# A change to a kernel

A Trainium2 kernel in raw Bass. Each change is traced through the code before it is run; then its result is given, and at the end why.

## The inputs

From the reference program:

~~~python
kernel_name = 'mk_decoder_postln_d1_seqx_r4_5eb078'
~~~

The reference program's inputs, by name, type and shape:

~~~text
x: float32 [4, 1024, 256]
ctx_1024: float32 [4, 154, 256]
L0_attn_omega: float32 [1, 1, 512]
L0_attn_Win: float32 [1024, 256]
L0_attn_Wl: float32 [512, 512]
L0_attn_bl: float32 [512]
L0_attn_Wv: float32 [512, 512]
L0_attn_bv: float32 [512]
L0_attn_Wout: float32 [256, 512]
L0_ffn_w_freq_real: float32 [256, 256]
L0_ffn_w_freq_imag: float32 [256, 256]
L0_ffn_bias: float32 [256]
~~~

## The kernel

This version passes the check below. Parts that the changes do not touch are left out, as marked.

~~~python
import math
from contextlib import ExitStack
import concourse.bass as bass
from concourse import mybir
ALU = mybir.AluOpType
ACT = mybir.ActivationFunctionType
AX = mybir.AxisListType
F32 = mybir.dt.float32
BF16 = mybir.dt.bfloat16
I32 = mybir.dt.int32
P = 128
B, T, D = 4, 1024, 256
DI = 512
KD = D // P
CT = DI // P
L = 32
NCH = 4
GT = L * NCH
NG = T // GT
CB = CT * B
SEG = NCH * CB
# ... lines 22 to 27 left out
def recurrence_block(nc, dram, HG, cst):
    with ExitStack() as ctx:
        def sb(name, shape, dt=F32):
            return ctx.enter_context(nc.sbuf_tensor(name, shape, dt))
        def sem(name):
            return ctx.enter_context(nc.semaphore(name))
        bank = [ctx.enter_context(nc.psum_tensor(f"bank{i}", [P, 512], F32)) for i in range(8)]
        PJ = bank[0:4]
        GR, TI, CQ, CP = bank[4:8]
        win_t = sb("win_t", [P, KD, 2 * DI])
        wc = sb("wc", [P, 2, KD, DI])
        bias = cst["bias"]
        tri = cst["tri"]
        xT = sb("xT", [P, 2, KD, B, GT])
        lam = [sb(f"lam{i}", [P, SEG, L1]) for i in range(2)]
        S = sb("S", [P, SEG, L1])
# ... lines 44 to 47 left out
        keep = sb("keep", [P, CB, L1])
        sz = sb("sz", [P, 2, NTOK])
        E = sb("E", [P, CB, L1])
        H = [sb(f"H{i}", [P, CB, L1]) for i in range(2)]
        gm = sb("gm", [P, NCH, 2, L])
        vc = sb("vc", [P, NCH, 2])
        negc = [sb(f"negc{i}", [P, NCH]) for i in range(2)]
        w = [sb(f"w{i}", [P, NCH]) for i in range(2)]
        N = sb("N", [P, NCH, L])
        Tm = sb("Tm", [P, NCH, L])
        St = sb("St", [P, NCH, L])
# ... lines 59 to 64 stand in the diff
        HGf = HG[:, :, :, :].rearrange("p c b t -> p (c b t)")
        wlv = HGf[:, 0:2 * CT * DI].rearrange("p (w i j) -> p w i j", w=2, i=CT)
        win_x = HGf[:, 2 * CT * DI:2 * CT * DI + CT * D].rearrange("p (i d) -> p i d", i=CT)
        ld = {k: sem("ld_" + k) for k in ("w", "small", "x0", "x1")}
        s_const, s_wc, s_wce, s_slope = sem("s_const"), sem("s_wc"), sem("s_wce"), sem("s_slope")
        pe = {k: sem("pe_" + k) for k in "lzvx"}
        ev = {k: sem("ev_" + k) for k in "lvxz"}
        act_sz = sem("act_sz")
        s_fix = sem("s_fix")
        s_scan, s_gex, s_lam, s_ginv = sem("s_scan"), sem("s_gex"), sem("s_lam"), sem("s_ginv")
        s_u, s_kb, s_nb, s_a, s_rng = sem("s_u"), sem("s_kb"), sem("s_nb"), sem("s_a"), sem("s_rng")
        pe_gram, s_t, pe_y, act_y, pe_t = sem("pe_gram"), sem("s_t"), sem("pe_y"), sem("act_y"), sem("pe_t")
        pe_q, s_qs, pe_p, s_e, s_h, s_g = sem("pe_q"), sem("s_qs"), sem("pe_p"), sem("s_e"), sem("s_h"), sem("s_g")
        xfree = sem("xfree")
        s_flag = sem("s_flag")
# ... lines 80 to 83 left out
        def _(sp_):
            sp_.dma_start(wlv, dram["wlv_t"].rearrange("w (i p) j -> p w i j", p=P)).then_inc(ld["w"], 16)
            sp_.dma_start(win_x, dram["win"][0:DI, :].rearrange("(i p) d -> p i d", p=P)).then_inc(ld["w"], 16)
            sp_.dma_start(win_t[:, :, :], dram["win_t"].rearrange("(k p) n -> p k n", p=P)).then_inc(ld["w"], 16)
            sp_.dma_start(bias[:, :, :], dram["bias"]).then_inc(ld["small"], 16)
            for k in ("tri", "eye", "quad", "last"):
                sp_.dma_start(cst[k][:], dram[k]).then_inc(ld["small"], 16)
            def load_x(g, par):
                for k in range(KD):
                    sp_.dma_start(xT[:, par, k], dram["x_t"][k][:, :, bass.ds(g * GT, GT)]).then_inc(ld[f"x{par}"], 16)
            load_x(0, 0)
            load_x(1, 1)
            with sp_.Fori(1, NG // 2) as pair:
                for par in range(2):
                    sp_.wait_ge(pe["x"], (pair * 2 + (par - 1)) * CT)
                    load_x(pair * 2 + par, par)
        def group_loop(eng, body):
            body(-1, 1, False, True, True)
            with eng.Fori(0, NG // 2 - 1) as pair:
                body(pair * 2, 0, True, True, True)
                body(pair * 2 + 1, 1, True, True, True)
            body(NG - 2, 0, True, True, False)
            body(NG - 1, 1, True, False, False)
        @block.tensor
        def _(te):
            te.wait_ge(ld["w"], 48)
            for j in range(2):
                for m in range(KD):
                    for i in range(CT):
# ... lines 113 to 132 stand in the diff
                for n in range(NCH):
                    for c in range(CT):
                        for b in range(B):
                            s = (n * CT + c) * B + b
# ... lines 137 to 147 stand in the diff
                        last = te.matmul(TI[q, L * n:L * n + L], N[q, n, :], St[q, n, :], start=True, stop=True)
# ... lines 149 to 155 stand in the diff
                        last = te.matmul(TI[q, P + L * n:P + L * n + L], Ym[q, n, :], Tm[q, n, :], start=True, stop=True)
                last.then_inc(pe_t, 1)
            def chain_q(g, par, n):
                te.wait_ge(s_h, NCH * g + n + 1)
                h0 = H[(n + 1) % 2]
                for c in range(CT):
                    for b in range(B):
                        last = te.matmul(CQ[L * b:L * b + L, 0:1], U[par][:, (n * CT + c) * B + b, :],
                                         h0[:, c * B + b, L:L1], start=(c == 0), stop=(c == CT - 1))
                last.then_inc(pe_q, 1)
            def chain_p(g, par, n):
                te.wait_ge(s_qs, NCH * g + n + 1)
# ... lines 168 to 173 stand in the diff
                project("l", 0, 0, c)
            def body(g, par, chain, do_vx, do_zl):
                nxt = 1 - par
                if chain:
                    chain_q(g, par, 0)
                if do_vx:
                    project("v", g + 1, nxt, 0)
                if chain:
                    chain_p(g, par, 0)
                if do_vx:
                    for c in range(1, CT):
                        project("v", g + 1, nxt, c)
                if chain:
                    chain_q(g, par, 1)
                if do_vx:
                    project("x", g + 1, nxt, 0)
                if chain:
                    chain_p(g, par, 1)
                if do_vx:
                    for c in range(1, CT):
                        project("x", g + 1, nxt, c)
                if chain:
                    chain_q(g, par, 2)
                if do_zl:
                    project("z", g + 2, par, 0)
                if chain:
                    chain_p(g, par, 2)
                if do_zl:
                    project("z", g + 2, par, 1)
                if do_vx:
                    gram(g + 1, nxt)
                if do_zl:
                    project("z", g + 2, par, 2)
# ... lines 207 to 215 stand in the diff
                    project("l", g + 2, par, 0)
                if chain:
                    chain_p(g, par, 3)
                for lv in range(1, len(LEVELS)):
# ... lines 220 to 228 stand in the diff
        @block.scalar
        def _(act):
            act.wait_ge(s_slope, 2)
            act.activation(sp[:, 1], sp[:, 0], ACT.Exp, scale=-1.0).then_inc(s_slope, 1)
            act.wait_ge(s_slope, 4)
            act.activation(sp[:, 3], sp[:, 2], ACT.Ln).then_inc(s_slope, 1)
            for i in range(4):
# ... lines 236 to 242 stand in the diff
                act.wait_ge(pe["z"], CT * G + c + 1)
                if not (isinstance(G, int) and G == 0 and c < 2):
                    act.wait_ge(ev["z"], CT * G + c - 1)
                act.activation(sz[:, c % 2, :], PJ[c][:, :], ACT.Sigmoid).then_inc(act_sz, 1)
            def evac_l(G, par, c):
                act.wait_ge(pe["l"], CT * G + c + 1)
                act.activation(seg(lam[par], 0, c)[:, :, :, 1:L1], bank_view(c), ACT.Sigmoid,
                               bias=bias[:, 0, c:c + 1]).then_inc(ev["l"], 1)
            def evac_y(G, lv):
                act.wait_ge(pe_y, len(LEVELS) * G + lv + 1)
                act.activation(Ym[:, :, :].rearrange("p n l -> p (n l)"), TI[:, 0:P], ACT.Copy).then_inc(act_y, 1)
# ... lines 254 to 257 left out
            def body(g, par, chain, do_vx, do_zl):
                nxt = 1 - par
                G = g + 1
                if do_vx:
                    if chain:
                        act.wait_ge(s_h, NCH * g + 1)
                    for c in range(CT):
                        act.wait_ge(pe["v"], CT * G + c + 1)
                        act.activation(seg(V[nxt], 0, c), bank_view(c), ACT.Identity,
                                       bias=bias[:, 1, c:c + 1]).then_inc(ev["v"], 1)
                    act.wait_ge(s_scan, NCH * (G + 1))
                    for c in range(CT):
                        act.activation(seg(U[nxt], 0, c), seg(S, 0, c)[:, :, :, 0:L], ACT.Exp,
                                       scale=slope[:, 0, c:c + 1]).then_inc(s_gex, 1)
                    for c in range(CT):
                        lc = seg(lam[nxt], 0, c)[:, :, :, 1:L1]
                        act.activation(lc, lc, ACT.Exp, scale=slope[:, 0, c:c + 1]).then_inc(s_lam, 1)
                    act.wait_ge(s_gex, CT * (G + 1))
                    for c in range(CT):
                        sc = seg(S, 0, c)
                        act.activation(sc, sc, ACT.Exp, scale=slope[:, 1, c:c + 1]).then_inc(s_ginv, 1)
                    for c in range(CT):
                        act.wait_ge(pe["x"], CT * G + c + 1)
                        act.activation(seg(X[nxt], 0, c), bank_view(c), ACT.Copy).then_inc(ev["x"], 1)
                if do_zl:
# ... lines 283 to 285 left out
                if do_vx:
                    evac_y(G, 0)
                if do_zl:
# ... lines 289 to 291 left out
                    evac_l(g + 2, par, 0)
                for lv in range(1, len(LEVELS)):
                    if do_vx:
                        evac_y(G, lv)
                    if do_zl:
                        evac_l(g + 2, par, lv)
# ... lines 298 to 309 stand in the diff
            dve.wait_ge(s_slope, 1)
            dve.tensor_tensor(sp[:, 0], om, sp[:, 4], ALU.max).then_inc(s_slope, 1)
            dve.wait_ge(s_slope, 3)
            dve.tensor_scalar(sp[:, 2], sp[:, 1], 1.0, None, ALU.add).then_inc(s_slope, 1)
            dve.wait_ge(s_slope, 5)
            steps = [
                lambda: dve.tensor_scalar(sp[:, 4], sp[:, 2], 1.0, None, ALU.subtract),
                lambda: dve.tensor_scalar(sp[:, 5], sp[:, 4], 0.0, None, ALU.is_equal),
                lambda: dve.tensor_tensor(sp[:, 4], sp[:, 4], sp[:, 5], ALU.add),
                lambda: dve.reciprocal(sp[:, 6], sp[:, 4]),
                lambda: dve.tensor_tensor(sp[:, 3], sp[:, 3], sp[:, 6], ALU.mult),
                lambda: dve.tensor_tensor(sp[:, 3], sp[:, 3], sp[:, 5], ALU.add),
                lambda: dve.tensor_tensor(sp[:, 3], sp[:, 3], sp[:, 1], ALU.mult),
                lambda: dve.scalar_tensor_tensor(sp[:, 7], om, 0.0, sp[:, 3], ALU.max, ALU.add),
                lambda: dve.tensor_scalar(slope[:, 0], sp[:, 7], -8.0, None, ALU.mult),
                lambda: dve.tensor_scalar(slope[:, 1], sp[:, 7], 8.0, None, ALU.mult),
# ... lines 326 to 329 left out
            def mul_z(G, c):
                dve.wait_ge(act_sz, CT * G + c + 1)
                out = HG[:, c, :, bass.ds(G * GT, GT)]
                dve.tensor_tensor(out, PJ[c][:, :].rearrange("p (b t) -> p b t", b=B),
# ... lines 334 to 336 left out
            def prefix(G, par):
                dve.wait_ge(ev["l"], CT * (G + 1))
                if isinstance(G, int) and G == 0:
                    dve.memset(lam[par][:, 0:CB, 1:2], 0.0).then_inc(s_fix, 1)
# ... lines 341 to 343 left out
                for n in range(NCH):
                    dve.tensor_tensor_scan(flat(S, n), keep[:, :, :].rearrange("p s l -> p (s l)"), flat(lam[par], n),
                                           0.0, ALU.mult, ALU.add).then_inc(s_scan, 1)
            def make_u(G, par):
                dve.wait_ge(ev["v"], CT * (G + 1))
                if isinstance(G, int) and G == 0:
                    dve.memset(V[par][:, 0:CB, 0:1], 0.0).then_inc(s_fix, 1)
                    dve.wait_ge(s_fix, 2)
                dve.wait_ge(s_gex, CT * (G + 1))
                dve.tensor_tensor(U[par][:, :, :], U[par][:, :, :], V[par][:, :, :], ALU.mult).then_inc(s_u, 1)
            def make_k(G, par):
                dve.wait_ge(s_ginv, CT * (G + 1))
                if not (isinstance(G, int) and G == 0):
# ... lines 357 to 362 stand in the diff
            def make_b(G, par):
                dve.wait_ge(ev["x"], CT * (G + 1))
                if isinstance(G, int) and G == 0:
                    dve.tensor_copy(H[1][:, :, L], X[0][:, 0:CB, 0]).then_inc(s_h, 1)
                    dve.wait_ge(s_h, 1)
                dve.scalar_tensor_tensor(X[par][:, :, :], lam[par][:, :, 1:L1], 1.0, X[par][:, :, :],
                                         ALU.subtract, ALU.mult).then_inc(s_nb, 1)
                dve.wait_ge(s_nb, G + 1)
                dve.tensor_tensor(KB[:, :, 1, :], X[par][:, :, :], S[:, :, 1:L1], ALU.mult).then_inc(s_kb, 1)
            def mask(k):
                return tri[:, k, :].unsqueeze(1).broadcast_to([P, NCH, L])
            def t_start(G, par):
# ... lines 375 to 380 left out
                dve.tensor_reduce(vc[:, :, :], gm[:, :, :, :], AX.X, ALU.add).then_inc(s_t, 1)
# ... lines 382 to 397 left out
                dve.tensor_tensor(Tm[:, :, :], Tm[:, :, :], mask(0), ALU.add).then_inc(s_t, 1)
                dve.wait_ge(s_t, base + 9)
                dve.transpose(St[:, :, :], Tm[:, :, :]).then_inc(s_t, 1)
                dve.wait_ge(s_t, base + 10)
            def level(G, par, lv):
                base = TOPS * G + TSTART + 3 * lv
                dve.wait_ge(pe_t, len(LEVELS) * G + lv + 1)
                R = TI[:, P:2 * P].rearrange("p (n l) -> p n l", n=NCH)
                dve.tensor_tensor(gm[:, :, 0, :], R, mask(3 + lv), ALU.mult).then_inc(s_t, 1)
                dve.wait_ge(s_t, base + 1)
                dve.tensor_tensor(Tm[:, :, :], Tm[:, :, :], gm[:, :, 0, :], ALU.add).then_inc(s_t, 1)
                dve.wait_ge(s_t, base + 2)
                if lv < len(LEVELS) - 1:
                    dve.transpose(St[:, :, :], Tm[:, :, :]).then_inc(s_t, 1)
                    dve.wait_ge(s_t, base + 3)
                else:
                    for b in range(B):
                        q = slice(L * b, L * b + L)
                        dve.transpose(Sd[par][q, :, b, :], Tm[q, :, :]).then_inc(s_t, 1)
                    dve.wait_ge(s_t, base + 2 + B)
            def chain(g, par, n):
# ... lines 419 to 421 left out
                dve.tensor_copy(E[:, :, 0:1], h0[:, :, L:L1]).then_inc(s_e, 1)
# ... lines 423 to 427 left out
                dve.tensor_tensor(E[:, :, 1:L1].rearrange("p (c b) l -> p c b l", c=CT),
# ... lines 429 to 431 left out
                dve.tensor_tensor(E[:, :, 1:L1], E[:, :, 1:L1], X[par][:, s0:s0 + CB, :], ALU.subtract).then_inc(s_e, 1)
                dve.wait_ge(s_e, 3 * q + 3)
                dve.tensor_tensor_scan(h1[:, :, :].rearrange("p s l -> p (s l)"), flat(lam[par], n),
                                       E[:, :, :].rearrange("p s l -> p (s l)"), 0.0, ALU.mult, ALU.add).then_inc(s_h, 1)
# ... lines 436 to 440 left out
            for c in range(CT):
                mul_z(0, c)
            def body(g, par, do_chain, do_vx, do_zl):
                nxt = 1 - par
                if do_chain:
# ... lines 446 to 459 stand in the diff
                if do_vx:
                    t_start(g + 1, nxt)
                if do_zl:
                    mul_z(g + 2, 2)
                    mul_z(g + 2, 3)
                if do_vx:
                    level(g + 1, nxt, 0)
                if do_chain:
                    chain(g, par, 3)
                if do_vx:
                    for lv in range(1, len(LEVELS)):
                        level(g + 1, nxt, lv)
# ... lines 472 to 478 left out
def general_recurrence_block(nc, dram, HG, cst):
    with ExitStack() as ctx:
        def sb(name, shape, dt=F32):
            return ctx.enter_context(nc.sbuf_tensor(name, shape, dt))
        def sem(name):
            return ctx.enter_context(nc.semaphore(name))
        bank = [ctx.enter_context(nc.psum_tensor(f"g_bank{i}", [P, 512], F32)) for i in range(8)]
        PJ, PC, SUM = bank[0:4], bank[4:6], bank[6]
        win_t = sb("g_win_t", [P, KD, 2 * DI])
        win_x = sb("g_win_x", [P, CT, D])
        wlv = sb("g_wlv", [P, 2, CT, DI])
        wc = sb("g_wc", [P, 2, KD, DI])
        xg = sb("g_x", [P, KD, B, GT])
        lam = sb("g_lam", [P, CB, GT])
# ... lines 493 to 500 left out
        s = {k: sem("g_" + k) for k in ("w", "x", "wc", "wce", "init", "pj", "sig", "ev", "lam", "evz", "fix", "nb",
# ... lines 502 to 513 left out
        def _(sp):
            def program():
                sp.dma_start(wlv[:], dram["wlv_t"].rearrange("w (i p) j -> p w i j", p=P)).then_inc(s["w"], 16)
                sp.dma_start(win_x[:], dram["win"][0:DI, :].rearrange("(i p) d -> p i d", p=P)).then_inc(s["w"], 16)
                sp.dma_start(win_t[:], dram["win_t"].rearrange("(k p) n -> p k n", p=P)).then_inc(s["w"], 16)
                def body(g, first):
                    if not first:
                        sp.wait_ge(s["pj"], 4 * CT * g)
                    for k in range(KD):
                        src = dram["x_t"][k][:, :, bass.ds(g * GT, GT)]
                        sp.dma_start(xg[:, k], src).then_inc(s["x"], 16)
                groups(sp, body)
            when_flagged(sp, program)
        @block.tensor
        def _(te):
            def program():
                te.wait_ge(s["w"], 48)
                for j in range(2):
                    for m in range(KD):
                        for i in range(CT):
                            last = te.matmul(PJ[2 * j + m][:, :], win_x[:, i, m * P:(m + 1) * P], wlv[:, j, i, :],
                                             start=(i == 0), stop=(i == CT - 1))
                        last.then_inc(s["wc"], 1)
                te.wait_ge(s["wce"], 4)
                te.wait_ge(s["init"], 2)
                def body(g, first):
                    te.wait_ge(s["x"], (g + 1) * (16 * KD))
                    if not first:
                        te.wait_ge(s["done"], g)
                    for n in range(4 * CT):
                        kind, c = n // CT, n % CT
# ... lines 545 to 550 left out
                        for k in range(KD):
                            if kind in (0, 2):
                                lhs = wc[:, kind // 2, k, c * P:(c + 1) * P]
                            else:
                                o = DI * (kind == 1) + c * P
                                lhs = win_t[:, k, o:o + P]
# ... lines 557 to 564 left out
        def _(act):
            def program():
                for i in range(4):
                    act.wait_ge(s["wc"], i + 1)
                    act.activation(wc[:, i // 2, i % 2, :], PJ[i][:, :], ACT.Copy).then_inc(s["wce"], 1)
                def body(g, first):
                    for n in range(4 * CT):
                        kind, c = n // CT, n % CT
# ... lines 573 to 575 left out
                        if kind == 0:
                            act.activation(lam[:, own, :], flat, ACT.Sigmoid, bias=cst["bias"][:, 0, c:c + 1]).then_inc(s["ev"], 1)
# ... lines 578 to 583 left out
                    for c in range(CT):
                        own = slice(c * B, c * B + B)
                        act.activation(lam[:, own, :], lam[:, own, :], ACT.Exp, scale=cst["slope"][:, 0, c:c + 1]).then_inc(s["lam"], 1)
# ... lines 587 to 589 left out
        def _(dve):
            def program():
# ... lines 592 to 594 left out
                def body(g, first):
                    for c in range(CT):
                        dve.wait_ge(s["sig"], g * CT + (c + 1))
                        hz = HG[:, c, :, bass.ds(g * GT, GT)]
                        dve.tensor_tensor(hz, hz, PJ[c][:, :].rearrange("p (b t) -> p b t", b=B), ALU.mult).then_inc(s["evz"], 1)
                    dve.wait_ge(s["evz"], (g + 1) * CT)
                    dve.wait_ge(s["ev"], (g + 1) * (3 * CT))
                    dve.wait_ge(s["lam"], (g + 1) * CT)
                    if first:
                        dve.memset(lam[:, :, 0:1], 0.0).then_inc(s["fix"], 1)
                        dve.memset(v[:, :, 0:1], 1.0).then_inc(s["fix"], 1)
                        dve.wait_ge(s["fix"], 2)
                    dve.scalar_tensor_tensor(xi[:, :, :], lam[:, :, :], 1.0, xi[:, :, :], ALU.subtract, ALU.mult).then_inc(s["nb"], 1)
                    with dve.Fori(0, GT) as t:
# ... lines 609 to 611 left out
                        lt = lam[:, :, at].rearrange("p s o -> p (s o)")
# ... lines 613 to 616 left out
                        dve.tensor_reduce(sm[:, :, :], SUM[:, 0:2 * CB].rearrange("p (two c b) -> p two b c", two=2, c=CT),
                                          AX.X, ALU.add).then_inc(s["step"], 1)
# ... lines 619 to 626 left out
                        dve.tensor_tensor(h[:, :], h[:, :], u[:, :], ALU.add).then_inc(s["step"], 1)
# ... lines 628 to 640 left out
NI = T // P
NT = B * NI
SR = 154
LANES = 32
CW = T // LANES
STEPS = SR + LANES - 1
PAD = LANES - 1
PITCH = SR + 2 * PAD
REC = CW + 1
BIG = 1e30
EPS = 1e-5
KF = KD
# ... lines 653 to 656 left out
def project_and_distance_block(nc, dram, HG, X1, Zd, cst):
    with ExitStack() as ctx:
        def sb(name, shape, dt=F32):
            return ctx.enter_context(nc.sbuf_tensor(name, shape, dt))
        def sem(name):
            return ctx.enter_context(nc.semaphore(name))
        bank = [ctx.enter_context(nc.psum_tensor(f"b_bank{i}", [P, 512], F32)) for i in range(8)]
        PO, PT, PD, PA, PB = bank[0:2], bank[2:4], bank[4:6], bank[6], bank[7]
        wout = sb("wout", [P, CT, D])
        ctxT = sb("ctxT", [P, KD, B, SR])
        sq = sb("sq", [P, KD, B, SR])
        AA = sb("AA", [P, SR])
        x1T = sb("x1T", [P, KD, B, T])
        st = sb("st", [P, 2, 6])
        mv = sb("mv", [P, NT, 2])
        sd = sb("sd", [P, NT])
        rs = sb("rs", [P, NT])
        ssq = sb("ssq", [P, NT])
        junk = sb("junk", [P, 2, D])
# ... lines 676 to 694 stand in the diff
                if i == 0:
                    te.wait_ge(ld_w, 16)
                if i >= 2:
                    te.wait_ge(s_add, i - 1)
                for c in range(CT):
                    last = te.matmul(PO[i % 2][:, 0:D], token_tile(HG[:, c], i), wout[:, c, :],
                                     start=(c == 0), stop=(c == CT - 1))
                last.then_inc(pe_o, 1)
            def turn(i):
                te.wait_ge(s_x1, i + 1)
                if i >= 2:
                    te.wait_ge(s_x1T, i - 1)
                for k in range(KD):
                    last = te.transpose(PT[i % 2][:, k * P:(k + 1) * P], X1[:, i, k * P:(k + 1) * P], cst["eye"][:, :])
                last.then_inc(pe_tr, 1)
            def norms(t):
                te.wait_ge(s_mb, t + 1)
                for b in range(B):
# ... lines 713 to 731 stand in the diff
                for b in range(B):
                    last = te.matmul(PA[L * b:L * b + L, 0:SR], ones[:, :], sq[:, k, b, :],
# ... lines 734 to 753 stand in the diff
                if 1 <= i <= NT:
                    j = i - 1
                    act.wait_ge(s_x1, j + 1)
# ... lines 757 to 775 stand in the diff
            dve.memset(Zd[:, :, 0:PAD], BIG).then_inc(s_pad, 1)
            dve.memset(Zd[:, :, PAD + SR:PITCH], BIG).then_inc(s_pad, 1)
            dve.memset(cst["eps"][:, :], EPS).then_inc(s_pad, 1)
            dve.wait_ge(ld_c, 16)
            dve.tensor_tensor(sq[:], ctxT[:], ctxT[:], ALU.mult).then_inc(s_sq, 1)
# ... lines 781 to 790 stand in the diff
                    dve.bn_stats(st[:, i % 2, :], X1[:, i, :]).then_inc(s_st, 1)
                    dve.wait_ge(s_st, i + 1)
                    dve.bn_aggr(mv[:, i, :], st[:, i % 2, :]).then_inc(s_mv, 1)
                if 1 <= i <= NT:
                    j = i - 1
                    dve.wait_ge(s_sd, j + 1)
# ... lines 797 to 799 left out
                    dve.tensor_scalar(X1[:, j, :], X1[:, j, :], mv[:, j, 0:1], rs[:, j:j + 1],
                                      ALU.subtract, ALU.mult).then_inc(s_x1, 1)
                if i >= 2 and (i - 2) % B == B - 1 and i - 2 < NT:
                    t = (i - 2) // B
                    dve.wait_ge(s_ssq, B * (t + 1))
                    if t >= 1:
# ... lines 806 to 825 stand in the diff
        def sb(name, shape, dt=F32):
            return ctx.enter_context(nc.sbuf_tensor(name, shape, dt))
        def sem(name):
            return ctx.enter_context(nc.semaphore(name))
        Dof, Rof = 0, STEPS * REC
# ... lines 831 to 837 left out
        PR = 2 * CW
        one_left = sb("one_left", [P, STEPS, PR], BF16)
        up_diag = sb("up_diag", [P, STEPS, PR], BF16)
        G = [sb(f"G{i}", [P, PR], BF16) for i in range(2)]
        Pk = Zd[:, :, :].rearrange("p j i -> p (j i)")[:, 0:STEPS * PR // 2].bitcast(BF16).rearrange("p (k m) -> p k m", m=PR)
# ... lines 843 to 850 left out
        bank = [ctx.enter_context(nc.psum_tensor(f"c_bank{i}", [P, 512], F32)) for i in range(4)]
        tb = [ctx.enter_context(nc.psum_tensor(f"c_tb{i}", [P, 8, P], BF16)) for i in range(4)]
        ld_f, ld_c = sem("c_ld_f"), sem("c_ld_c")
        s_init, s_skew, s_min, s_row, s_edge = (sem("c_" + k) for k in ("init", "skew", "min", "row", "edge"))
        s_ch, s_bw, s_g, s_back, s_path = (sem("c_" + k) for k in ("ch", "bw", "g", "back", "path"))
        s_zq, pe_z, s_pt, s_split, pe_m, s_m, s_cz = (sem("c_" + k) for k in ("zq", "pe_z", "pt", "split", "pe_m", "m", "cz"))
        block = ctx.enter_context(nc.Block())
        REM = SR - P
        @block.sync
        def _(sp):
            for i, k in enumerate(("cos", "sin", "msin")):
                sp.dma_start(trg[i][:, :, :], dram[k].rearrange("(k p) n -> p k n", p=P)).then_inc(ld_f, 16)
            for i, k in enumerate(("w_re", "w_im")):
                sp.dma_start(wri[:, i], dram[k].rearrange("(k p) n -> p k n", p=P)).then_inc(ld_f, 16)
            cr = dram["ctx"].rearrange("b s d -> s b d")
            sp.dma_start(cf[:, :, :], cr[0:P]).then_inc(ld_c, 16)
            sp.wait_ge(s_split, 5)
            sp.dma_start(cf[0:REM], cr[P:SR]).then_inc(ld_c, 16)
        @block.gpsimd
        def _(pool):
            n = 0
            for sl, rows in ((0, P), (1, REM)):
                pool.wait_ge(ld_c, 16 * (sl + 1))
# ... lines 874 to 884 left out
        def _(te):
# ... lines 886 to 906 left out
            for q in range(LANES // 8):
                if q >= 2:
                    te.wait_ge(s_pt, 2 * (q - 1))
                for j in range(8):
                    jb = 8 * q + j
# ... lines 912 to 929 left out
        def _(dve):
# ... lines 931 to 941 left out
            dve.tensor_copy(back[:, :], cst["last"][:, :]).then_inc(s_init, 1)
# ... lines 943 to 947 left out
            for k in range(STEPS):
                m = M[k % 2]
                if k >= 1:
                    dve.wait_ge(s_row, k)
                    dve.stream_shuffle(edge[:, :], R[:, k, CW:REC], shift).then_inc(s_edge, 1)
                    dve.tensor_tensor(m[:, 1:REC], R[:, k, 1:REC], R[:, k, 0:CW], ALU.min).then_inc(s_min, 1)
                    dve.wait_ge(s_edge, k)
                    dve.wait_ge(s_min, k)
                dve.tensor_tensor_scan(R[:, k + 1, :], m[:, :], Dk[:, k, :], edge[:, 0:1],
                                       ALU.min, ALU.add).then_inc(s_row, 1)
# ... lines 958 to 981 left out
            for n in range(STEPS):
# ... lines 983 to 993 left out
                dve.tensor_tensor_scan(Pk[:, k, :], one_left[:, k, :], g[:, :], back[:, 0:1],
                                       ALU.mult, ALU.add).then_inc(s_path, 1)
            dve.wait_ge(s_path, STEPS)
            dst = view(Zq, PAD, (1, STEPS), (PITCH - 1, LANES))
            dve.transpose(dst, view(Pk, PR - 2, (PR, STEPS), (-2, CW))).then_inc(s_zq, 1)
def output_block(nc, dram, X1, PTa, PTb, Cs, Mf, cst):
    REM = SR - P
    with ExitStack() as ctx:
        def sb(name, shape, dt=F32):
            return ctx.enter_context(nc.sbuf_tensor(name, shape, dt))
        def sem(name):
            return ctx.enter_context(nc.semaphore(name))
        bank = [ctx.enter_context(nc.psum_tensor(f"d_bank{i}", [P, 512], F32)) for i in range(6)]
        PE_, PT, PF = bank[0:2], bank[2:4], bank[4:6]
# ... lines 1008 to 1014 left out
        s = {k: sem("d_" + k) for k in ("ld", "pe_x", "add", "st", "mv", "sd", "rs", "x2", "pe_t", "x2T", "pe_f", "xb",
                                        "add2", "st2", "mv2", "sd2", "rs2", "y", "out")}
        block = ctx.enter_context(nc.Block())
        LAG_T, LAG_F, LAG_Y = 3, 5, 7
        @block.sync
        def _(sp):
            sp.dma_start(bias[:, :], dram["ffn_bias"].rearrange("(o d) -> o d", o=1).broadcast_to([P, D])).then_inc(s["ld"], 16)
            ot = dram["out"].rearrange("(b i p) d -> p i b d", b=B, p=P)
            for i in range(NI):
                sp.wait_ge(s["y"], B * (i + 1))
                sp.dma_start(ot[:, i], X1[:, i * B:(i + 1) * B, :]).then_inc(s["out"], 16)
            sp.wait_ge(s["out"], 16 * NI)
        @block.tensor
        def _(te):
            for i in range(NT + LAG_F):
                if i < NT:
                    b, t = i % B, i // B
                    if i >= 2:
                        te.wait_ge(s["add"], i - 1)
                    n = 0
                    for sl, rows, pt in ((0, P, PTa), (1, REM, PTb)):
                        lhs = token_tile(pt[0:rows], i)
# ... lines 1037 to 1057 left out
        def _(pool):
            pool.wait_ge(s["ld"], 16)
            for i in range(NT):
# ... lines 1061 to 1063 left out
                pool.tensor_tensor(xb[:, i % 4, :], X1[:, i, :], bias[:, :], ALU.add).then_inc(s["xb"], 1)
        @block.scalar
        def _(act):
            for i in range(NT + LAG_Y):
                if i < NT:
                    act.wait_ge(s["mv"], i + 1)
                    act.activation(sd[:, 0, i:i + 1], mv[:, 0, i, 1:2], ACT.Sqrt, bias=cst["eps"][:, 0:1]).then_inc(s["sd"], 1)
                if LAG_T <= i < NT + LAG_T:
# ... lines 1072 to 1075 left out
                    act.activation(x2T[:, j % 4].rearrange("p k t -> p (k t)"), PT[j % 2][:, 0:KD * P], ACT.Copy).then_inc(s["x2T"], 1)
                if i >= LAG_Y - 1 and i - LAG_Y + 1 < NT:
                    j = i - LAG_Y + 1
                    act.wait_ge(s["mv2"], j + 1)
                    act.activation(sd[:, 1, j:j + 1], mv[:, 1, j, 1:2], ACT.Sqrt, bias=cst["eps"][:, 0:1]).then_inc(s["sd2"], 1)
        @block.vector
        def _(dve):
            def stats(i, half, m, a, b_, c_):
                slot = 2 * half + i % 2
                dve.wait_ge(s[a], i + 1)
                dve.bn_stats(st[:, slot, :], X1[:, i, :]).then_inc(s[b_], 1)
# ... lines 1087 to 1095 left out
            for i in range(NT + LAG_Y + 1):
                if i < NT:
                    dve.wait_ge(s["pe_x"], i + 1)
                    dve.tensor_tensor(X1[:, i, :], X1[:, i, :], PE_[i % 2][:, 0:D], ALU.add).then_inc(s["add"], 1)
# ... lines 1100 to 1102 left out
                if i >= LAG_Y - 1 and i - LAG_Y + 1 < NT:
# ... lines 1104 to 1107 left out
                    dve.tensor_tensor(X1[:, j, :], xb[:, j % 4, :], PF[j % 2][:, 0:D], ALU.add).then_inc(s["add2"], 1)
# ... lines 1109 to 1111 left out
def build_program(nc, dram):
    with ExitStack() as ctx:
        HG = ctx.enter_context(nc.sbuf_tensor("HG", [P, CT, B, T], F32))
        cst = {"tri": ctx.enter_context(nc.sbuf_tensor("tri", [P, 8, L], F32)),
               "eye": ctx.enter_context(nc.sbuf_tensor("eye", [P, P], F32)),
               "quad": ctx.enter_context(nc.sbuf_tensor("quad", [P, 4], F32)),
               "last": ctx.enter_context(nc.sbuf_tensor("last", [P, 1], F32)),
               "bias": ctx.enter_context(nc.sbuf_tensor("bias", [P, 3, CT], F32)),
               "slope": ctx.enter_context(nc.sbuf_tensor("slope", [P, 2, CT], F32)),
               "flag": ctx.enter_context(nc.sbuf_tensor("flag", [1, 1], I32)),
               "eps": ctx.enter_context(nc.sbuf_tensor("eps", [P, 1], F32))}
        recurrence_block(nc, dram, HG, cst)
        general_recurrence_block(nc, dram, HG, cst)
        X1 = ctx.enter_context(nc.sbuf_tensor("x_all", [P, NT, D], F32))
        Zd = ctx.enter_context(nc.sbuf_tensor("Zd", [P, LANES, PITCH], F32))
# ... lines 1127 to 1144 left out
def transform_tables():
    import numpy as np
    n = np.arange(D)
    turn = 2 * np.pi * (np.outer(n, n) % D) / D
# ... lines 1149 to 1157 left out
def kernel(x, ctx_1024, L0_attn_omega, L0_attn_Win, L0_attn_Wl, L0_attn_bl, L0_attn_Wv, L0_attn_bv, L0_attn_Wout,
# ... lines 1159 to 1182 left out
    ins, dram = {}, {}
    for name, a in arrays.items():
        a = np.ascontiguousarray(a)
        ins["in_" + name] = a
        dram[name] = nc.dram_tensor("in_" + name, a.shape, mybir.dt.from_np(a.dtype), kind="ExternalInput").ap()
    dram["out"] = nc.dram_tensor("out_y", (B * T, D), F32, kind="ExternalOutput").ap()
# ... lines 1189 to 1191 left out
~~~

## The check

Each version is built for the chip and then run in the instruction-level simulator with its race detector on. The run must end, and the outputs must be finite and agree with the reference within bounds. A version can fail by a data race, a semaphore race, a deadlock, NaN or inf, wrong values, a read of memory that it has not written, or a refusal by the build. The simulator fills memory that was never written with NaN and refuses most reads of bytes that still belong to an earlier tile. The race detector takes semaphore waits and drains, with what follows from them, as order. Queue order serves between TensorE's matmuls and transposes, except in the row-tile case below; on another engine it does not order a compute instruction's write after an earlier compute instruction's read, whatever the distance. It also counts as data races, when nothing orders them, two engines on one PSUM bank and 32-partition quadrant, reads included; two matmuls from different row tiles of one tiling mode into one bank and quadrant; and two Pool instructions in which different Q7 cores both read or both write the same 16 partitions, the cores being counted from each operand's start partition. A wait on an engine's compute instruction covers its earlier compute instructions. Most reads of SBUF or PSUM bytes last written under another tensor's name are refused, padding included.

## Change 1, to the kernel above

~~~diff
--- before.py
+++ after.py
@@ -59,6 +59,7 @@
         Ym = sb("Ym", [P, NCH, L])
         Sd = [sb(f"Sd{i}", [P, NCH, B, L]) for i in range(2)]
         qs = sb("qs", [P, 1])
+        idle = sb("idle", [P, L], BF16)
         rng = sb("rng", [P, NG])
         sp = sb("sp", [P, 8, CT])
         slope = cst["slope"]
@@ -113,20 +114,25 @@
                         last = te.matmul(PJ[2 * j + m][:, :], win_x[:, i, m * P:(m + 1) * P], wlv[:, j, i, :],
                                          start=(i == 0), stop=(i == CT - 1))
                     last.then_inc(s_wc, 1)
-            def project(kind, G, par, c):
+            def multiply(kind, par, c, k):
+                if kind in "lv":
+                    lhs = wc[:, 0 if kind == "l" else 1, k, c * P:(c + 1) * P]
+                else:
+                    o = DI * (kind == "z") + c * P
+                    lhs = win_t[:, k, o:o + P]
+                return te.matmul(PJ[c][:, :], lhs, xT[:, par, k, :, :], start=(k == 0), stop=(k == KD - 1))
+            def project(kind, G, par, c, halves=(0, 1)):
+                if halves == (1,):
+                    multiply(kind, par, c, 1).then_inc(pe[kind], 1)
+                    return
                 before = {"l": ("z", 0), "v": ("l", 0), "x": ("v", 0), "z": ("x", 1)}[kind]
                 if not (kind == "z" and isinstance(G, int) and G == 0):
                     te.wait_ge(ev[before[0]], CT * (G - before[1]) + c + 1)
                 if kind == "z" and c == 0:
                     te.wait_ge(ld[f"x{par}"], (G - par + 2) * (8 * KD))
-                for k in range(KD):
-                    if kind in "lv":
-                        lhs = wc[:, 0 if kind == "l" else 1, k, c * P:(c + 1) * P]
-                    else:
-                        o = DI * (kind == "z") + c * P
-                        lhs = win_t[:, k, o:o + P]
-                    last = te.matmul(PJ[c][:, :], lhs, xT[:, par, k, :, :], start=(k == 0), stop=(k == KD - 1))
-                last.then_inc(pe[kind], 1)
+                multiply(kind, par, c, 0)
+                if halves == (0, 1):
+                    multiply(kind, par, c, 1).then_inc(pe[kind], 1)
             def gram(G, par):
                 te.wait_ge(s_kb, 2 * (G + 1))
                 te.wait_ge(s_u, G + 1)
@@ -137,11 +143,11 @@
                             last = te.matmul(GR[L * b:L * b + L, 2 * L * n:2 * L * (n + 1)], U[par][:, s, :],
                                              KB[:, s, :, :], start=(c == 0), stop=(c == CT - 1))
                 last.then_inc(pe_gram, 1)
-            def carry(t):
-                te.matmul(TI[0:L, 2 * P:2 * P + 1], t[:, 0, :], t[:, 0, 0:1], start=True, stop=True)
+            def carry():
+                te.matmul(TI[0:L, 2 * P:2 * P + 1], idle[:, 0:L], idle[:, 0:1], start=True, stop=True)
             def level_y(G, lv):
                 te.wait_ge(s_t, TOPS * G + TSTART + 3 * lv)
-                carry(St)
+                carry()
                 for n in range(NCH):
                     for b in range(B):
                         q = slice(L * b, L * b + L)
@@ -149,7 +155,7 @@
                 last.then_inc(pe_y, 1)
             def level_t(G, lv):
                 te.wait_ge(act_y, len(LEVELS) * G + lv + 1)
-                carry(Ym)
+                carry()
                 for n in range(NCH):
                     for b in range(B):
                         q = slice(L * b, L * b + L)
@@ -168,6 +174,7 @@
                 te.matmul(CP[:, 0:P], qs[:, 0:1].broadcast_to([P, P]), Sd[par][:, n, :, :],
                           start=True, stop=True).then_inc(pe_p, 1)
             te.wait_ge(s_wce, 4)
+            te.wait_ge(s_const, 9)
             for c in range(CT):
                 project("z", 0, 0, c)
             for c in range(CT):
@@ -207,9 +214,11 @@
                 if do_vx:
                     level_y(g + 1, 0)
                 if do_zl:
-                    project("z", g + 2, par, 3)
+                    project("z", g + 2, par, 3, (0,))
                 if do_vx:
                     level_t(g + 1, 0)
+                if do_zl:
+                    project("z", g + 2, par, 3, (1,))
                 if chain:
                     chain_q(g, par, 3)
                 if do_zl:
@@ -220,9 +229,11 @@
                     if do_vx:
                         level_y(g + 1, lv)
                     if do_zl:
-                        project("l", g + 2, par, lv)
+                        project("l", g + 2, par, lv, (0,))
                     if do_vx:
                         level_t(g + 1, lv)
+                    if do_zl:
+                        project("l", g + 2, par, lv, (1,))
             group_loop(te, body)
             te.wait_ge(s_flag, 2)
             te.matmul(CQ[0:1, 1:2], rng[:, 1:2], keep[:, 0, 1:2], start=True, stop=True).then_inc(s_flag, 1)
@@ -236,7 +247,7 @@
                 act.wait_ge(s_wc, i + 1)
                 act.activation(wc[:, i // 2, i % 2, :], PJ[i][:, :], ACT.Copy).then_inc(s_wce, 1)
             act.wait_ge(ld["small"], 80)
-            act.wait_ge(s_const, 8)
+            act.wait_ge(s_const, 9)
             def bank_view(c):
                 return PJ[c][:, :].rearrange("p (b n l) -> p b n l", b=B, n=NCH)
             def evac_z(G, c):
@@ -298,12 +309,12 @@
             group_loop(act, body)
         @block.vector
         def _(dve):
-            consts = [(lam[0], 0.0), (lam[1], 0.0), (S, 0.0), (keep, 1.0), (E, 0.0), (Sd[0], 0.0), (Sd[1], 0.0)]
+            consts = [(lam[0], 0.0), (lam[1], 0.0), (S, 0.0), (keep, 1.0), (E, 0.0), (Sd[0], 0.0), (Sd[1], 0.0), (idle, 0.0)]
             for i, (t, val) in enumerate(consts):
                 dve.memset(t[:], val).then_inc(s_const, 1)
             dve.wait_ge(s_const, len(consts))
             dve.memset(keep[:, :, 0:1], 0.0).then_inc(s_const, 1)
-            dve.wait_ge(s_const, 8)
+            dve.wait_ge(s_const, 9)
             dve.wait_ge(ld["small"], 80)
             om = bias[:, 2, :]
             dve.tensor_scalar(sp[:, 4], om, -1.0, None, ALU.mult).then_inc(s_slope, 1)
@@ -357,6 +368,7 @@
                     dve.wait_ge(pe_gram, G)
                 dve.tensor_tensor(KB[:, :, 0, :], V[par][:, :, :], S[:, :, 0:L], ALU.mult).then_inc(s_kb, 1)
                 dve.tensor_reduce(rng[:, bass.ds(G, 1)], S[:, :, L], AX.X, ALU.max).then_inc(s_rng, 1)
+            def make_a(G, par):
                 dve.wait_ge(s_lam, CT * (G + 1))
                 dve.wait_ge(s_kb, 2 * G + 1)
                 dve.tensor_tensor(V[par][:, :, :], V[par][:, :, :], lam[par][:, :, 1:L1], ALU.mult).then_inc(s_a, 1)
@@ -446,14 +458,16 @@
                     chain(g, par, 0)
                 if do_vx:
                     prefix(g + 1, nxt)
-                    make_u(g + 1, nxt)
                 if do_chain:
                     chain(g, par, 1)
                 if do_vx:
+                    make_u(g + 1, nxt)
                     make_k(g + 1, nxt)
-                    make_b(g + 1, nxt)
                 if do_chain:
                     chain(g, par, 2)
+                if do_vx:
+                    make_b(g + 1, nxt)
+                    make_a(g + 1, nxt)
                 if do_zl:
                     mul_z(g + 2, 0)
                     mul_z(g + 2, 1)
@@ -676,19 +690,21 @@
         mb = sb("mb", [P, B, 4])
         bb = sb("bb", [P, LANES])
         ones = sb("ones", [P, L])
-        ld_w, ld_x, ld_c = sem("b_ld_w"), sem("b_ld_x"), sem("b_ld_c")
+        ld_w, ld_c = sem("b_ld_w"), sem("b_ld_c")
+        ld_x = [sem(f"b_ld_x{i}") for i in range(NI)]
         s_sq, s_one, pe_aa, s_aa = sem("b_sq"), sem("b_one"), sem("pe_aa"), sem("s_aa")
         pe_o, s_add, s_st, s_mv, s_sd, s_rs, s_x1 = (sem("b_" + k) for k in ("pe_o", "add", "st", "mv", "sd", "rs", "x1"))
         s_ssq, pe_tr, s_x1T, s_mb, pe_bb, s_bb = (sem("b_" + k) for k in ("ssq", "pe_tr", "x1T", "mb", "pe_bb", "bb"))
         pe_d, s_d2, s_cl, s_zd, s_pad = (sem("b_" + k) for k in ("pe_d", "d2", "cl", "zd", "pad"))
         block = ctx.enter_context(nc.Block())
+        LAG_T, LAG_D, LAG_Z = 3, 7, 8
         @block.sync
         def _(sp):
+            sp.dma_start(ctxT[:, :, :, :], dram["ctx_t"].rearrange("k p b s -> p k b s")).then_inc(ld_c, 16)
             sp.dma_start(wout[:, :, :], dram["wout_t"].rearrange("(c p) d -> p c d", p=P)).then_inc(ld_w, 16)
             xt = dram["x_tok"].rearrange("(b i p) d -> p i b d", b=B, p=P)
             for i in range(NI):
-                sp.dma_start(X1[:, i * B:(i + 1) * B, :], xt[:, i]).then_inc(ld_x, 16)
-            sp.dma_start(ctxT[:, :, :, :], dram["ctx_t"].rearrange("k p b s -> p k b s")).then_inc(ld_c, 16)
+                sp.dma_start(X1[:, i * B:(i + 1) * B, :], xt[:, i]).then_inc(ld_x[i], 16)
         @block.tensor
         def _(te):
             def attention_out(i):
@@ -713,19 +729,18 @@
                     last = te.matmul(PB[L * b:L * b + L, 4 * t:4 * t + 4], cst["tri"][:, 0, :], mb[:, b, :],
                                      start=True, stop=True)
                 last.then_inc(pe_bb, 1)
-            def distances(t):
-                te.wait_ge(s_x1T, B * (t + 1))
-                for h in range(2):
-                    pair = 2 * t + h
-                    if pair >= 2:
-                        te.wait_ge(s_d2, 2 * (pair - 1))
-                    for s in range(2):
-                        j0 = (2 * pair + s) * CW
-                        for k in range(KD):
-                            for b in range(B):
-                                last = te.matmul(PD[h][L * b:L * b + L, s * SR:(s + 1) * SR], x1T[:, k, b, j0:j0 + CW],
-                                                 ctxT[:, k, b, :], start=(k == 0), stop=(k == KD - 1))
-                    last.then_inc(pe_d, 1)
+            def distances(jb):
+                if jb % B == 0:
+                    te.wait_ge(s_x1T, jb + B)
+                if jb >= 4 and jb % 2 == 0:
+                    te.wait_ge(s_d2, jb - 2)
+                s = jb % 2
+                for k in range(KD):
+                    for b in range(B):
+                        last = te.matmul(PD[jb // 2 % 2][L * b:L * b + L, s * SR:(s + 1) * SR],
+                                         x1T[:, k, b, jb * CW:(jb + 1) * CW], ctxT[:, k, b, :],
+                                         start=(k == 0), stop=(k == KD - 1))
+                last.then_inc(pe_d, 1)
             te.wait_ge(s_one, 1)
             te.wait_ge(s_sq, 1)
             for k in range(KD):
@@ -734,20 +749,21 @@
                                      start=(k == 0), stop=(k == KD - 1))
             last.then_inc(pe_aa, 1)
             te.wait_ge(s_sq, 2)
-            for i in range(NT + 3):
+            for i in range(NT + LAG_D):
                 if i < NT:
                     attention_out(i)
-                if 3 <= i:
-                    turn(i - 3)
-                    if i % B == 2:
-                        norms((i - 3) // B)
-                        distances((i - 3) // B)
+                if LAG_T <= i < NT + LAG_T:
+                    turn(i - LAG_T)
+                if i % B == 2 and B <= i < NT + B:
+                    norms(i // B - 1)
+                if i >= LAG_D:
+                    distances(i - LAG_D)
         @block.scalar
         def _(act):
             act.wait_ge(s_pad, 3)
             act.wait_ge(pe_aa, 1)
             act.activation(AA[:, :], PA[:, 0:SR], ACT.Copy).then_inc(s_aa, 1)
-            for i in range(NT + 3):
+            for i in range(NT + LAG_Z + 1):
                 if i < NT:
                     act.wait_ge(s_mv, i + 1)
                     act.activation(sd[:, i:i + 1], mv[:, i, 1:2], ACT.Sqrt, bias=cst["eps"][:, 0:1]).then_inc(s_sd, 1)
@@ -757,19 +773,17 @@
                     if j >= 2:
                         act.wait_ge(s_ssq, j - 1)
                     act.activation(junk[:, j % 2, :], X1[:, j, :], ACT.Square, accum_out=ssq[:, j:j + 1]).then_inc(s_ssq, 1)
-                if 3 <= i:
-                    j = i - 3
+                if LAG_T <= i < NT + LAG_T:
+                    j = i - LAG_T
                     act.wait_ge(pe_tr, j + 1)
                     out = x1T[:, :, j % B, (j // B) * P:(j // B + 1) * P]
                     act.activation(out, PT[j % 2][:, 0:KD * P].rearrange("p (k t) -> p k t", k=KD),
                                    ACT.Copy).then_inc(s_x1T, 1)
-                    if i % B == 2:
-                        t = j // B
-                        for h in range(2):
-                            pair = 2 * t + h
-                            act.wait_ge(s_cl, pair + 1)
-                            z = Zd[:, 2 * pair:2 * pair + 2, PAD:PAD + SR]
-                            act.activation(z, z, ACT.Sqrt).then_inc(s_zd, 1)
+                if i > LAG_Z and (i - LAG_Z) % 2 == 0:
+                    pair = (i - LAG_Z) // 2 - 1
+                    act.wait_ge(s_cl, pair + 1)
+                    z = Zd[:, 2 * pair:2 * pair + 2, PAD:PAD + SR]
+                    act.activation(z, z, ACT.Sqrt).then_inc(s_zd, 1)
         @block.vector
         def _(dve):
             dve.memset(ones[:, :], 1.0).then_inc(s_one, 1)
@@ -781,10 +795,10 @@
             dve.wait_ge(s_sq, 1)
             dve.tensor_scalar(ctxT[:], ctxT[:], -2.0, None, ALU.mult).then_inc(s_sq, 1)
             dve.wait_ge(s_aa, 1)
-            for i in range(NT + 4):
+            for i in range(NT + LAG_Z):
                 if i < NT:
                     if i % B == 0:
-                        dve.wait_ge(ld_x, 16 * (i // B + 1))
+                        dve.wait_ge(ld_x[i // B], 16)
                     dve.wait_ge(pe_o, i + 1)
                     dve.tensor_tensor(X1[:, i, :], X1[:, i, :], PO[i % 2][:, 0:D], ALU.add).then_inc(s_add, 1)
                     dve.wait_ge(s_add, i + 1)
@@ -806,20 +820,19 @@
                         dve.wait_ge(pe_bb, t)
                     dve.tensor_tensor(mb[:, :, :], ssq[:, B * t:B * t + B].unsqueeze(2).broadcast_to([P, B, 4]),
                                       cst["quad"][:, :].unsqueeze(1).broadcast_to([P, B, 4]), ALU.mult).then_inc(s_mb, 1)
-                if i >= 4 and (i - 4) % B == B - 1:
-                    t = (i - 4) // B
+                if i % B == 2 and B < i < NT + B:
+                    t = i // B - 1
                     dve.wait_ge(pe_bb, t + 1)
                     dve.tensor_copy(bb[:, 4 * t:4 * t + 4], PB[:, 4 * t:4 * t + 4]).then_inc(s_bb, 1)
                     dve.wait_ge(s_bb, t + 1)
-                    for h in range(2):
-                        pair = 2 * t + h
-                        dve.wait_ge(pe_d, pair + 1)
-                        for s in range(2):
-                            jb = 2 * pair + s
-                            dve.scalar_tensor_tensor(Zd[:, jb, PAD:PAD + SR], PD[h][:, s * SR:(s + 1) * SR],
-                                                     bb[:, jb:jb + 1], AA[:, :], ALU.add, ALU.add).then_inc(s_d2, 1)
-                        dve.wait_ge(s_d2, 2 * (pair + 1))
-                        z = Zd[:, 2 * pair:2 * pair + 2, PAD:PAD + SR]
+                if i >= LAG_Z:
+                    jb = i - LAG_Z
+                    dve.wait_ge(pe_d, jb + 1)
+                    dve.scalar_tensor_tensor(Zd[:, jb, PAD:PAD + SR], PD[jb // 2 % 2][:, jb % 2 * SR:(jb % 2 + 1) * SR],
+                                             bb[:, jb:jb + 1], AA[:, :], ALU.add, ALU.add).then_inc(s_d2, 1)
+                    if jb % 2 == 1:
+                        dve.wait_ge(s_d2, jb + 1)
+                        z = Zd[:, jb - 1:jb + 1, PAD:PAD + SR]
                         dve.tensor_scalar(z, z, 0.0, None, ALU.max).then_inc(s_cl, 1)
 def alignment_block(nc, dram, HG, Zd, PTa, PTb, Cs, Mf, cst):
     with ExitStack() as ctx:
~~~

### Trace

1. Hunks in order.
- New SBUF tensor `idle` [P, L] BF16.
- `project` gains `halves`; `multiply` issues one k step into PJ[c].
- `carry()` reads `idle` instead of St or Ym and writes TI[0:32, 256].
- TensorE waits on `s_const` 9.
- z c=3 and l lv=1..3 are split around `level_t` (PJ, TI).
- ScalarE and VectorE wait on `s_const` 9; `consts` gains `idle`.
- `make_a` is split from `make_k`; the VectorE body is reordered (U, V, KB, X, lam).
- `ld_x` becomes 8 semaphores; the ctxT load moves first.
- `distances(jb)` handles one slot per call (PD, `pe_d`, `s_d2`, `s_x1T`); the TensorE loop uses LAG_T=3, LAG_D=7.
- ScalarE: the Sqrt of Zd moves to LAG_Z=8.
- VectorE: the bb copy moves, and PD is evacuated per jb.

2. `s_const`. Eight memsets plus the `keep[:, :, 0:1]` memset give 9, which matches all three waits. `idle` is written by `dve.memset` before `te.wait_ge(s_const, 9)`, and the first `carry` follows that wait. Both carry operands are BF16 in SBUF on 128 partitions, and the output is fp32 PSUM on partitions 0-31, so the operands are legal.

3. `carry`. Does `start=True` harm TI? It clears the bits of the bank in quadrant 0, but every TI matmul has start and stop of its own. It still follows the same `s_t` or `act_y` wait, and `pe_y`/`pe_t` are incremented by later matmuls. Dropping the read of St or Ym removes an access.

4. Split projections. NT=32, NG=8, CT=4. With `halves=(0,)` the waits run and k=0 starts PJ[3]; `level_t` writes only TI; `(1,)` adds k=1 and increments `pe[kind]`. `do_zl` guards both halves, so each projection still increments once. Nothing between the halves touches PJ[c], so the accumulation bits survive. Readers of PJ[c] wait on `pe["z"]` or `pe["l"]`, which fire on k=1. Can the later increment stall `level_t`? It waits on `act_y`; ScalarE issues `evac_y(G, lv)` before `evac_l(g + 2, par, lv)`, and `evac_y(G, 0)` precedes the `do_zl` block of lines 289 to 291. VectorE runs `mul_z(g + 2, 3)` after `t_start`, and that needs z3, which TensorE finishes directly after `level_t(g + 1, 0)`. No cycle forms.

5. VectorE reorder. New order: chain 0, prefix, chain 1, make_u, make_k, chain 2, make_b, make_a. TensorE runs `gram(g + 1)` after `chain_p(g, par, 2)` and z1; it waits on `s_kb` 2(G+1), which make_b now gives after chain 2. Chain 2 needs only `chain_p(…, 2)`, already issued. ScalarE waits on `s_scan` from prefix, which is unmoved. TensorE's x projections wait on `ev["v"]`, which does not depend on make_u. `s_kb` is still incremented by make_k first and make_b second. make_a overwrites V[par]: `s_kb` 2G+1 covers the read in make_k and the earlier read in make_u. make_b reads lam, and make_k's `s_ginv` wait covers the earlier ScalarE `s_lam` activations, which precede the `s_ginv` ones. Any consumers of `s_a` would lie in lines that are left out.

6. Loads. Each X1 load has its own semaphore, waited at 16 for i = 0, 4, …, 28 with index i // B = 0..7. `ld_c` is still waited at 16 before `sq`. No count is shared.

7. Counts in the distance block. TensorE: i runs 0..38; turn(0..31) at i=3..34; norms at i=6, 10, …, 34 gives t=0..7; distances(0..31) at i=7..38. distances(0) waits `s_x1T` 4, and turn(3) was issued at i=6. jb=28 waits for 32, and turn(31) came at i=34. VectorE: jb=0..31 at i=8..39; bb copy at i=6..34 gives t=0..7. ScalarE: i=10 gives pair 0 and i=40 gives pair 15, so 16 `s_zd` increments. For progress: VectorE at i=6 waits `pe_bb` 1; norms(0) needs mb(0) from VectorE i=5 and comes after attention_out(6) (`s_add` 5) and turn(3) (`s_x1` 4), both given by VectorE i=4. ScalarE pair 0 at i=10 needs `s_cl` 1 from VectorE i=9, which needs `s_sd` 9 from ScalarE i=8. The chain is open.

8. PB bank. The bb copy of t reads PB[:, 4t:4t+4], and norms(t+1) writes the same bank. norms(t+1) waits on `s_mb` t+2, incremented at VectorE i=4t+9, later than the copy at i=4t+6; that wait covers the copy.

9. PD reuse. distances(4) writes PD[0] again and waits `s_d2` ≥ 2, which covers the reads of jb=0 and 1. jb=6 waits for 4 (reads 2 and 3, PD[1]); jb=30 waits for 28, and reads 26 and 27 are covered. Reuse across pairs is closed by `te.wait_ge(s_d2, jb - 2)`.

10. PD inside a pair. distances(0) writes PD[0][:, 0:154] and increments `pe_d` to 1. distances(1) writes PD[0][:, 154:308], the same bank, on all four quadrants (b=0..3). VectorE at i=8 runs `dve.wait_ge(pe_d, jb + 1)` with jb=0 and reads PD[0][:, 0:154] on 128 partitions. Is that read ordered against distances(1)? The old code incremented `pe_d` once per pair, after both slots, so it was. Now distances(1) has no wait of its own: `jb % B == 0` and `jb % 2 == 0` are both false.
- TensorE waits before it at i=8: `s_add` 7 (VectorE i=6), `s_x1` 6 (VectorE i=6), and `s_x1T` 4 (ScalarE i=6, which itself waited on `s_mv` 7 and `s_x1` 6). None of these reaches the read at the end of VectorE i=8.
- VectorE waits before the read: `pe_o` 9 is attention_out(8), issued before turn(5) and distances(1). `s_sd` 8 comes from ScalarE i=7, whose TensorE waits reach `pe_tr` 4 at most. `pe_bb` 1 and `pe_d` 1 are earlier than `distances(1)` too.
Neither direction is ordered. The Trainium skill, page "PSUM — Partial Sum Buffer", states that a TensorE write and a VectorE read on one bank and quadrant collide even at disjoint columns, and the check counts this as a data race. It occurs at the first pair and at every even jb up to 30.

11. Values in that pair. `start=(k == 0)` of the odd slot clears bits, not data, and the even slot's accumulation is finished by then, so the sums are intact in the simulator. bb[:, jb] needs copy jb // 4, done at i=4t+6 with the `s_bb` wait, before jb=4t is read at i=4t+8. The clamp of Zd waits on `s_d2` jb+1 and the Sqrt on `s_cl`.

12. Weighing. The recurrence changes in steps 2 to 5 close on their printed waits; any unseen users of `s_a` are the remaining unknown there. No build refusal or deadlock appears. The one fault found is the missing order between the VectorE read of PD[0][:, 0:154] and the TensorE write of PD[0][:, 154:308], which no semaphore supplies on any schedule. The version is expected to fail with a PSUM bank conflict at jb=0 against jb=1.

Verdict before the run: it fails with a data race (chance of passing: 5 in 100).

### Result

The version failed with a data race.

~~~text
PsumBankConflict: PSUM bank conflict (core 0): DVE READ(b_bank4) and the earlier PE WRITE(b_bank4) both use PSUM bank 4, partitions 0-31, and nothing orders them: the earlier instruction is PE instruction #2490 and engine DVE is only synchronized with PE instructions through #2483.
Prior Instruction I-3456 :  PE Matmult out=[dt.float32@b_bank4_set+154:[[512, 32], [1, 154]]] in=[dt.float32@ctxT_set+616:[[1232, 128], [1, 154]], dt.float32@x1T_set+4128:[[8192, 128], [1, 32]]] start_tensor_calc=False stop_tensor_calc=True tile_size=(128, 32) tile_position=(0, 0) 
Current Instruction I-4348 : DVE TensorScalarPtr wait:S[b_pe_d]>=1 out=[dt.float32@Zd_set+31:[[6912, 128], [1, 154]]] in=[dt.float32@b_bank4_set:[[512, 128], [1, 154]], dt.float32@bb_set:[[32, 128], [1, 1]], dt.float32@AA_set:[[154, 128], [1, 154]]] op0=AluOpType.add reverse0=False op1=AluOpType.add reverse1=False apply_transpose=False is_tensor_scalar_addr=False is_scalar_tensor_tensor=True is_tensor_tensor_scan=False negate_second_output=False  update:S[b_d2]++1
~~~

## Trying a fix

Step 10 found this. `b_bank4` is `PD[0]`; PE #2490 is `distances(1)` with k=1, b=0, writing from column 154. The order through #2483 is `pe_o` 9. The even read must wait for the odd slot's `pe_d`; that wait mends `PD[1]` too.

~~~diff
--- before.py
+++ after.py
@@ -828,5 +828,5 @@
                 if i >= LAG_Z:
                     jb = i - LAG_Z
-                    dve.wait_ge(pe_d, jb + 1)
+                    dve.wait_ge(pe_d, jb // 2 * 2 + 2)
                     dve.scalar_tensor_tensor(Zd[:, jb, PAD:PAD + SR], PD[jb // 2 % 2][:, jb % 2 * SR:(jb % 2 + 1) * SR],
                                              bb[:, jb:jb + 1], AA[:, :], ALU.add, ALU.add).then_inc(s_d2, 1)
~~~

Both reads of a pair now follow both slots' matmuls, and `s_d2` still guards the next write to that bank. The risk is a deadlock. At VectorE i=8 the wait needs `distances(1)` at TensorE i=8, whose latest needs are `s_add` 7, `s_x1` 6 and `s_x1T` 4, all given before. At jb=30 the count is 32, the total of `pe_d`. No odd slot waits on `s_d2`. What remains is a hidden later fault, which seems unlikely. Chance of passing: 91 in 100.

The patched version passed the check.

The pass confirms that the raised `pe_d` count closes the conflict and that the new wait makes no deadlock; the patched version was not run on a chip. It cures the fault by adding the order that was missing. The waits on `pe_d` are per pair again, as in the original kernel: the increment of an even slot alone releases no read. Instead of the raised count, a `te.wait_ge(s_d2, jb)` before odd slots would order the pair the other way (not tried).

## Why change 1 failed

The rule comes from the check and from the Trainium skill, page "PSUM — Partial Sum Buffer": two engines on one bank and quadrant need an order, even at disjoint columns. The original kernel shared the bank too, but `last.then_inc(pe_d, 1)` stood after both slots.

A chip would be harmed where the two overlap in time (not run): that page reports `PSUM_COLLISION`, status 1004, and mostly wrong read data.

The trace in hindsight. Step 10 decided the case and holds: it named the pair of accesses and showed order in neither direction. Step 4's "No cycle forms" rested partly on left-out ScalarE lines under `do_zl`, and step 5 left the consumers of `s_a` open; step 12 was therefore wrong to name the users of `s_a` as the only unknown left in the recurrence. The patched version changes only the count of one wait in the distance block, so its pass settles both doubts for the simulator's check. The repeat at every even jb up to 30 follows from the code, but the failing run stopped at jb=0.

To carry over. When a change makes a matmul's completion semaphore finer (per slot instead of per pair), check whether the next slot's matmuls write the same PSUM bank and quadrant that the released reader now reads; disjoint columns do not separate them, and an order in either direction does.
